# A change to a kernel

A Trainium2 kernel in raw Bass. Each change is traced through the code before it is run; then its result is given, and at the end why.

## The inputs

From the reference program:

~~~python
kernel_name = 'mk_audio_tower_d1_tok_audfeat768_r4_e9f6dd'
~~~

The reference program's inputs, by name, type and shape:

~~~text
x: float32 [8, 1024, 192]
L0_tok_w: float32 [192, 1]
L0_tok_b: float32 [1]
L0_attn_Wq: float32 [4, 192, 192]
L0_attn_bq: float32 [4, 192]
L0_attn_Wk: float32 [4, 192, 192]
L0_attn_bk: float32 [4, 192]
L0_attn_Wv: float32 [4, 192, 192]
L0_attn_bv: float32 [4, 192]
L0_attn_Wc: float32 [4, 192, 192]
L0_attn_bc: float32 [4, 192]
L0_attn_Wo: float32 [4, 192, 192]
L0_attn_bo: float32 [4, 192]
L0_attn_g1: float32 [4, 192]
L0_attn_b1: float32 [4, 192]
L0_attn_Wi: float32 [4, 192, 768]
L0_attn_bi: float32 [4, 768]
L0_attn_Wo2: float32 [4, 768, 192]
L0_attn_bo2: float32 [4, 192]
L0_attn_g2: float32 [4, 192]
L0_attn_b2: float32 [4, 192]
L0_ffn_enc_w: float32 [192, 64]
L0_ffn_enc_b: float32 [64]
L0_ffn_sw_w: float32 [64, 8]
L0_ffn_sw_b: float32 [8]
L0_ffn_w1: float32 [8, 192, 64]
L0_ffn_b1: float32 [8, 64]
L0_ffn_w2: float32 [8, 64, 192]
L0_ffn_b2: float32 [8, 192]
~~~

## The kernel

This version passes the check below. Parts that the changes do not touch are left out, as marked.

~~~python
from contextlib import ExitStack
import concourse.bass as bass
from concourse import mybir
ALU = mybir.AluOpType
ACT = mybir.ActivationFunctionType
F32 = mybir.dt.float32
BF16 = mybir.dt.bfloat16
I32 = mybir.dt.int32
AX = mybir.AxisListType
B, N, D = 8, 1024, 192
KEEP = int(round(N * 0.7))
L, H, DH = 4, 12, 16
F = 768
R, E = 64, 8
LN_EPS, BLOCK_EPS = 1e-5, 1e-12
T = 6
P = 120
S = T * P
HALF = S // 2
MT = 2
# ... lines 21 to 26 stand in the diff
SLOTS = STEPS + B + 1
Q_PARTS = (0, 0, 0, 1, 1, 2)
K_PARTS = (0, 1, 2, 0, 1, 0)
# ... lines 30 to 36 stand in the diff
def kept(t):
    return P if t < FULL else LAST
class Tally:
    def __init__(self, sem, before=0):
        self.sem, self.before, self.count = sem, before, 0
    def add(self, instruction, by=1):
        instruction.then_inc(self.sem, by)
        self.count += by
# ... lines 45 to 62 stand in the diff
    link(nc.vector.tensor_tensor(spread[:], stats[:, :, 1], stats[:, :, 4], ALU.subtract))
# ... lines 64 to 70 left out
def sort_tokens(nc, x, tok_w, tok_b, scores_d, sorted_d, state_d):
    with ExitStack() as ctx:
        sb = lambda name, shape, dt=F32: ctx.enter_context(nc.sbuf_tensor("so_" + name, shape, dt))
# ... lines 74 to 82 left out
        before = sb("before", [128, 128])
# ... lines 84 to 107 left out
        moments = sem("moments")
# ... lines 109 to 167 left out
        def _(dve):
# ... lines 169 to 205 left out
            for b in range(B):
# ... lines 207 to 211 left out
                combine_stats(nc, dve, done, stats, mean_var, mean_gap, D).then_inc(moments, 1)
                dve.wait_ge(moments, b + 1)
                dve.wait_ge(rstd_ready, b + 1)
                for t in range(T):
                    xt = kept_x[:, b, t * D:(t + 1) * D]
# ... lines 217 to 237 stand in the diff
        sem = lambda name: ctx.enter_context(nc.semaphore("la_" + name))
        q_stack = sb("q_stack", [ROWS, H, S], BF16)
        k_stack = sb("k_stack", [ROWS, H, S], BF16)
# ... lines 241 to 244 left out
        resid = sb("resid", [P, T, D])
        x1 = sb("x1", [P, T, D])
        xT = sb("xT", [DM, MT, S])
        featT = sb("featT", [DM, MT, S])
        ctxt = sb("ctx", [P, T, D])
# ... lines 250 to 253 left out
        v_aug = sb("v_aug", [P, T, H, 32])
        o_sb = sb("o_sb", [128, HALF])
# ... lines 256 to 265 left out
        ident = sb("ident", [128, 128])
# ... lines 267 to 275 stand in the diff
        mean_gap = sb("mean_gap", [P, T])
        eps = sb("eps", [P, T])
# ... lines 278 to 285 stand in the diff
        ffn_loaded = sem("ffn_loaded")
        qk_loaded = sem("qk_loaded")
        c_loaded = sem("c_loaded")
        m_loaded = sem("m_loaded")
# ... lines 290 to 294 left out
        o_copied = sem("o_copied")
        bank_full = sem("bank_full")
        bank_free = sem("bank_free")
# ... lines 298 to 300 left out
        max_ready = sem("max_ready")
        moments1 = sem("moments1")
        moments2 = sem("moments2")
# ... lines 304 to 308 left out
        resid_mid = sem("resid_mid")
# ... lines 310 to 321 left out
        def job_base(n):
            return n * STEP_JOBS + PRO_JOBS
        @block.sync
        def _(sp):
# ... lines 326 to 351 left out
            def store_parts(operand, count):
                sp.wait_ge(parts_ready, count)
# ... lines 354 to 356 left out
            def load_stack(stack, operand, order, loaded):
# ... lines 358 to 363 stand in the diff
            store_parts(1, 2)
# ... lines 365 to 368 left out
            with sp.Fori(0, STEPS) as n:
                sp.wait_ge(pv_done, n * STEP_TILES + TILE_CREDIT)
                sp.wait_ge(parts_stored, 16 * 9 * (n + 1))
                load_stack(q_stack, 0, Q_PARTS, qk_loaded)
                load_stack(k_stack, 2, K_PARTS, qk_loaded)
# ... lines 374 to 392 stand in the diff
            sp.dma_start(state_d[STEPS - 1].rearrange("(p t) d -> p t d", t=T), x1[:]).then_inc(x_stored, 16)
            sp.wait_ge(x_stored, 16 * (STEPS + 1) + 1)
            sp.wait_ge(parts_stored, 16 * 9 * (STEPS + 1))
            sp.wait_ge(c_loaded, 16 * 12 * (STEPS + 1))
            sp.wait_ge(proj_loaded, 16 * N_PROJ * (STEPS + 1))
        @block.tensor
        def _(pe):
            def mm(out, a, b, start=True, stop=True):
# ... lines 401 to 407 stand in the diff
                    for half in range(2):
                        bank = take(ring)
                        for t in range(3):
                            last = nc.tensor.transpose(job_ps[0:DM, bank, t * P:(t + 1) * P],
                                                       src[:, half * 3 + t, m * DM:(m + 1) * DM], ident[0:P, 0:P])
                        last.then_inc(bank_full, 1)
# ... lines 414 to 428 left out
            def scores(kind, tile, unit, gh, kt, pair):
                g, half = divmod(gh, 2)
                pe.wait_ge(exp_done, unit - 1 + UNIT_CREDIT)
                ks, qs, rows = (d_stack, c_stack, KQ) if kind == COS else (k_stack, q_stack, ROWS)
                for j in (2 * pair, 2 * pair + 1):
                    h = g * GH + j
                    diagonal = kind == COS and kt // 3 == half
                    last = mm(score_ps[0:P, j, 0:HALF], ks[0:rows, h, kt * P:(kt + 1) * P],
                              qs[0:rows, h, half * HALF:(half + 1) * HALF], True, not diagonal)
                    if diagonal:
                        at = (kt % 3) * P
                        last = mm(score_ps[0:P, j, at:at + P], ident16[0:P, 0:P], minus_ident[0:P, 0:P], False, True)
                last.then_inc(scores_ready, 1)
            def values(tile, span, gh, kt):
# ... lines 443 to 452 stand in the diff
                bank = take(ring)
                pe.wait_ge(o_copied, copies)
                for t in range(3):
                    last = nc.tensor.transpose(job_ps[0:P, bank, t * 128:(t + 1) * 128], o_sb[:, t * P:(t + 1) * P], ident[:])
                last.then_inc(bank_full, 1)
            def max_tile(ring, i):
                if i is None:
                    return
                h, qt, half = i // (2 * T), (i // 2) % T, i % 2
                bank = take(ring)
                if half == 0:
                    out, keys = job_ps[0:P, bank, 0:HALF], k_stack[0:KQ, h, 0:HALF]
                else:
# ... lines 466 to 480 stand in the diff
                    if i == 0:
                        pe.wait_ge(bank_free, ring.before + ring.count - 1 + BANK_CREDIT)
                    for t in (2 * i, 2 * i + 1):
                        for k in range(MT):
                            last = mm(job_ps[0:P, bank, (t % 2) * D:(t % 2 + 1) * D], featT[:, k, t * P:(t + 1) * P],
                                      wo[:, k, :], k == 0, k == 1)
                    last.then_inc(bank_full, 1)
            def mlp_in(ring, i):
# ... lines 489 to 492 left out
                for k in range(MT):
                    last = mm(job_ps[:, bank, 0:HALF], wi[:, k, m * 128:(m + 1) * 128],
                              featT[:, k, half * HALF:(half + 1) * HALF], k == 0, k == 1)
                last.then_inc(bank_full, 1)
            def mlp_out(ring, i, n):
                pe.wait_ge(gelu_done, n + 1)
                bank = take(ring)
                for t in (2 * i, 2 * i + 1):
                    for k in range(FM):
# ... lines 502 to 508 stand in the diff
            project_cv(ring, 0)
# ... lines 510 to 512 left out
            turn_features(ring, c_tok)
# ... lines 514 to 553 stand in the diff
                                    turn_features(ring, ctxt)
                                if gh == 0 and kt == 5:
                                    pe.wait_ge(ffn_loaded, 16 * N_FFN * (n + 1))
# ... lines 557 to 564 stand in the diff
                            else:
# ... lines 566 to 568 left out
                                    project_t(ring, wq, kt - 2)
# ... lines 570 to 582 stand in the diff
            output_projection(ring)
            pe.wait_ge(normed1, T * (STEPS + 1))
# ... lines 585 to 590 left out
        def _(act):
# ... lines 592 to 598 stand in the diff
                            tile = n * STEP_TILES + (kind * SPANS + gh) * T + kt
                            unit = n * STEP_UNITS + ((kind * SPANS + gh) * T + kt) * 2
                            for pair in range(2):
                                act.wait_ge(scores_ready, unit + pair + 1)
                                if pair == 0:
                                    act.wait_ge(pv_done, tile - 2 + TILE_CREDIT)
                                nc.scalar.activation(prob[:, kt % 3, 2 * pair:2 * pair + 2, :],
                                                     score_ps[0:P, 2 * pair:2 * pair + 2, 0:HALF], ACT.Exp,
                                                     scale=-1.0 if kind == COS else 1.0).then_inc(exp_done, 1)
# ... lines 608 to 610 left out
        def _(dve):
            def full(ring):
                bank, use = ring.take()
                dve.wait_ge(bank_full, use)
                return bank
# ... lines 616 to 655 left out
            def unit_c(count):
                dve.wait_ge(c_norm_ready, count)
                view = c_tok[:, :, :].rearrange("p t (h d) -> p (t h) d", d=DH)
                nc.vector.tensor_tensor(view, view, c_norm[:, :, None].broadcast_to([P, T * H, DH]),
                                        ALU.mult).then_inc(c_unit, 1)
            def place_v(count):
                dve.wait_ge(pv_done, count)
                nc.vector.tensor_copy(v_aug[:, :, :, 0:DH].rearrange("p t h d -> p (t h) d"),
# ... lines 664 to 670 stand in the diff
                sums = job_ps[0:P, bank, 0:3 * 128].rearrange("p (t j c) -> p t j c", t=3, j=GH)
# ... lines 672 to 675 left out
                nc.vector.tensor_tensor(out, sums[:, :, :, 0:DH], recip[:, :, :, None].broadcast_to([P, 3, GH, DH]),
                                        ALU.mult).then_inc(bank_free, 1)
                dve.wait_ge(bank_free, ring.before + ring.count + BANK_CREDIT)
                if kind == DOT:
                    nc.vector.tensor_tensor(target, target, partial[:, :, :], ALU.add).then_inc(ctx_ready, 1)
            def take_rows(ring, moments):
                for i in range(3):
                    bank = full(ring)
                    nc.vector.tensor_tensor(x1[:, 2 * i:2 * i + 2, :],
                                            job_ps[0:P, bank, 0:2 * D].rearrange("p (t d) -> p t d", t=2),
                                            resid[:, 2 * i:2 * i + 2, :], ALU.add).then_inc(bank_free, 1)
                dve.wait_ge(bank_free, ring.before + ring.count + BANK_CREDIT)
                for t in range(T):
                    done.add(nc.vector.bn_stats(stats[:, t, :], x1[:, t, :]))
                dve.wait_ge(vec, done.now())
                combine_stats(nc, dve, done, stats, mean_var, mean_gap, D).then_inc(moments, 1)
            def norm_rows(moments, rstd_ready, normed, n):
                dve.wait_ge(moments, n + 1)
# ... lines 694 to 697 left out
            def take_max(ring, i):
                if i is None:
# ... lines 700 to 710 stand in the diff
                    dve.wait_ge(vec, done.now())
                    done.add(nc.vector.tensor_copy(max_part[:, 0:T, i, :], view(0)))
                    dve.wait_ge(vec, done.now())
# ... lines 714 to 724 stand in the diff
                nc.vector.tensor_scalar(hid[:, m, half * HALF:(half + 1) * HALF], job_ps[:, bank, 0:HALF],
                                        bi_col[:, m:m + 1], None, ALU.add).then_inc(bank_free, 1)
            done = Tally(vec)
            done.add(nc.vector.memset(v_aug[:], 0.0))
# ... lines 729 to 735 stand in the diff
            nc.vector.memset(max_part[:], 0.0).then_inc(x_stored, 1)
# ... lines 737 to 743 stand in the diff
            for m in range(MT):
# ... lines 745 to 753 left out
            split(16 * 6, ring.count + BANK_CREDIT)
# ... lines 755 to 779 stand in the diff
                            if kind == COS:
                                if gh == 0 and kt == 3:
                                    dve.wait_ge(ctx_ready, SPANS * n + 1)
                                    copy_turned(ring, featT)
                                if gh == 0 and kt == 5:
                                    dve.wait_ge(resid_in, n + 1)
                                    dve.wait_ge(x_stored, 16 * n + 1)
# ... lines 787 to 794 stand in the diff
                                    copy_turned(ring, featT, g1_col, b1_col)
                            else:
                                if gh == 0 and kt == 3:
                                    dve.wait_ge(resid_mid, n + 1)
                                    take_rows(ring, moments2)
                                if gh == 1 and kt in (2, 3):
                                    if kt == 2:
                                        dve.wait_ge(squares, n + 2)
# ... lines 803 to 806 left out
                                if gh == 2 and kt == 1:
                                    dve.wait_ge(parts_ready, 3 * n + 4)
# ... lines 809 to 815 stand in the diff
                                        split(16 * (9 * n + 15), ring.before + ring.count + BANK_CREDIT)
# ... lines 817 to 823 stand in the diff
            copy_turned(ring, featT)
            dve.wait_ge(resid_in, STEPS + 1)
            dve.wait_ge(x_stored, 16 * STEPS + 1)
            take_rows(ring, moments1)
            norm_rows(moments1, rstd1, normed1, STEPS)
            copy_turned(ring, featT, g1_col, b1_col)
            for i in range(2 * FM):
                take_hidden(ring, i)
            dve.wait_ge(resid_mid, STEPS + 1)
            take_rows(ring, moments2)
            norm_rows(moments2, rstd2, normed2, STEPS)
        @block.gpsimd
        def _(gp):
            order = Tally(pool)
            def after(instruction):
                gp.wait_ge(pool, order.add(instruction))
# ... lines 840 to 843 left out
            def root(moments, ready, n):
                gp.wait_ge(moments, n + 1)
# ... lines 846 to 879 left out
            order = Tally(pool, start + 5 * STEPS)
# ... lines 881 to 883 left out
            root(moments2, rstd2, STEPS)
            result(STEPS)
# ... lines 886 to 892 stand in the diff
        sem = lambda name: ctx.enter_context(nc.semaphore("ex_" + name))
# ... lines 894 to 909 left out
        total = sb("total", [P, T])
        prob = sb("prob", [P, T, E])
        prob_max = sb("prob_max", [P, T])
        first = sb("first", [P, E])
# ... lines 914 to 921 left out
# ... lines 922 to 928 stand in the diff
        bank_full = sem("bank_full")
        bank_free = sem("bank_free")
        vec = sem("vec")
        moments = sem("moments")
# ... lines 933 to 943 left out
        def _(sp):
# ... lines 945 to 953 left out
            for k in range(MT):
# ... lines 955 to 966 stand in the diff
# ... lines 967 to 969 left out
        def _(gp):
            nc.gpsimd.memset(ident[:], 0.0).then_inc(pool, 1)
            nc.gpsimd.memset(spread[:], 1.0).then_inc(pool, 1)
            for e in range(E):
                nc.gpsimd.memset(first[:, e:e + 1], float(E - e)).then_inc(consts, 1)
# ... lines 975 to 984 left out
            with gp.Fori(0, B) as b:
                gp.wait_ge(moments, b + 1)
# ... lines 987 to 990 left out
        def _(pe):
            def mm(out_, a, b_, start=True, stop=True):
                return nc.tensor.matmul(out_, a, b_, start=start, stop=stop)
# ... lines 994 to 1006 stand in the diff
                        bank = take()
                        for t in range(3):
                            last = nc.tensor.transpose(job_ps[0:DM, bank, t * P:(t + 1) * P],
                                                       y[:, half * 3 + t, m * DM:(m + 1) * DM], ident[0:P, 0:P])
                        last.then_inc(bank_full, 1)
# ... lines 1012 to 1045 left out
                for i in range(3):
                    bank = take()
                    for t in (2 * i, 2 * i + 1):
# ... lines 1049 to 1051 left out
                        last = mm(to, onehotT[:, t * P:(t + 1) * P], b2[:], False, True)
                    last.then_inc(bank_full, 1)
                assert ring.count == EX_JOBS
        @block.scalar
        def _(act):
# ... lines 1057 to 1074 stand in the diff
                def full():
                    bank, use = ring.take()
                    dve.wait_ge(bank_full, use)
                    return bank
# ... lines 1079 to 1091 left out
                for m in range(MT):
                    for half in range(2):
                        bank = full()
                        nc.vector.tensor_copy(yT[:, m, half * HALF:(half + 1) * HALF],
                                              job_ps[0:DM, bank, 0:HALF]).then_inc(bank_free, 1)
                for half in range(2):
                    bank = full()
                    nc.vector.tensor_scalar(encT[:, half * HALF:(half + 1) * HALF], job_ps[0:R, bank, 0:HALF],
                                            enc_b[:, 0:1], None, ALU.add).then_inc(bank_free, 1)
# ... lines 1101 to 1107 stand in the diff
                    for half in range(2):
                        bank = full()
# ... lines 1110 to 1125 left out
                for c in range(EC):
                    for half in range(2):
                        bank = full()
                        part = hid[:, c, half * HALF:(half + 1) * HALF]
                        nc.vector.tensor_tensor(part, part, job_ps[:, bank, 0:HALF], ALU.mult).then_inc(bank_free, 1)
                dve.wait_ge(out_stored, 32 * b + 1)
                for i in range(3):
                    bank = full()
                    for t in (2 * i, 2 * i + 1):
# ... lines 1135 to 1137 left out
                        if t % 2:
# ... lines 1139 to 1145 stand in the diff
    sorted_d = nc.dram_tensor("sorted_scratch", (B * N, D), F32, kind="Internal").ap()
    state_d = nc.dram_tensor("state_scratch", (SLOTS, S, D), F32, kind="Internal").ap()
# ... lines 1148 to 1177 left out
~~~

## The check

Each version is built for the chip and then run in the instruction-level simulator with its race detector on. The run must end, and the outputs must be finite and agree with the reference within bounds. A version can fail by a data race, a semaphore race, a deadlock, NaN or inf, wrong values, a read of memory that it has not written, or a refusal by the build. The simulator fills memory that was never written with NaN and refuses most reads of bytes that still belong to an earlier tile. The race detector takes semaphore waits and drains, with what follows from them, as order. Queue order serves between TensorE's matmuls and transposes, except in the row-tile case below; on another engine it does not order a compute instruction's write after an earlier compute instruction's read, whatever the distance. It also counts as data races, when nothing orders them, two engines on one PSUM bank and 32-partition quadrant, reads included; two matmuls from different row tiles of one tiling mode into one bank and quadrant; and two Pool instructions in which different Q7 cores both read or both write the same 16 partitions, the cores being counted from each operand's start partition. A wait on an engine's compute instruction covers its earlier compute instructions. Most reads of SBUF or PSUM bytes last written under another tensor's name are refused, padding included.

## Change 1, to the kernel above

~~~diff
--- before.py
+++ after.py
@@ -21,6 +21,7 @@
 DM = D // MT
 FM = F // 128
 XT = N // 128
+COS, DOT = 0, 1
 GROUPS, GH = 3, 4
 SPANS = GROUPS * 2
 STEPS = L * B
@@ -30,7 +31,7 @@
 KQ = len(Q_PARTS) * DH
 ROWS = KQ + 3
 MAX_TILES = H * T * 2
-MAX_PER_TILE = 5
+GROUP_TILES = GH * T * 2
 HIDDEN_AT = (0, 3, 5)
 LAST = (KEEP - 1) // T
 FULL = KEEP - LAST * T
@@ -45,18 +46,21 @@
         return self.before + self.count
     def now(self):
         return self.before + self.count
-def max_tile_at(gh, kt, i):
-    n = ((gh - 1) * T + kt) * MAX_PER_TILE + i
-    return n if gh and n < MAX_TILES else None
+def max_tile_at(kind, gh, kt, i):
+    if kind == COS:
+        n = ((gh - 2) * T + kt) * 4 + i
+        return n if gh >= 2 and i < 4 else None
+    n = 2 * GROUP_TILES + (gh * T + kt) * 3 + i
+    return n if n < 3 * GROUP_TILES and i < 3 else None
 def hidden_at(gh, kt):
     return ((gh - 2) * len(HIDDEN_AT) + HIDDEN_AT.index(kt)) if gh >= 2 and kt in HIDDEN_AT else None
 class Ring:
-    def __init__(self, before=0):
-        self.before, self.count = before, 0
+    def __init__(self, depth, before=0, bank=0):
+        self.depth, self.before, self.bank, self.count = depth, before, bank, 0
     def take(self):
         k = self.count
         self.count += 1
-        return k % 2, self.before + k + 1
+        return (self.bank + k) % self.depth, self.before + k + 1
 def combine_stats(nc, dve, done, stats, mean_var, spread, width):
     def link(instruction):
         dve.wait_ge(done.sem, done.add(instruction))
@@ -217,21 +221,31 @@
                     nc.vector.tensor_scalar(xt, xt, mean_var[:, t, 0:1], rstd[:, t:t + 1],
                                             ALU.subtract, ALU.mult).then_inc(normed, 1)
                 dve.wait_ge(normed, T * (b + 1))
-COS, DOT = 0, 1
 SPAN_UNITS = T * 2
 STEP_UNITS = 2 * SPANS * SPAN_UNITS
 STEP_TILES = 2 * SPANS * T
 STEP_SPANS = 2 * SPANS
 PRO_JOBS = 4 + T + 4 + 4 + 4
 TAIL_JOBS = 4 + 3 + 4 + FM * 2 + 3
-STEP_JOBS = PRO_JOBS + TAIL_JOBS + STEP_SPANS + MAX_TILES + 2
-COS_JOBS = 4 + 3 + 4 + 2 * FM + SPANS + MAX_TILES
-TURNED_MAX_JOBS = COS_JOBS + 2
-DOT_JOBS = TURNED_MAX_JOBS + 4 + T + 1 + 3
-UNIT_CREDIT, TILE_CREDIT, BANK_CREDIT = 2, 3, 2
-VEC_PRO, VEC_STEP = 18, 57
+STEP_JOBS = PRO_JOBS + TAIL_JOBS + STEP_SPANS + MAX_TILES + GROUPS
+MAX_DONE_AT = ((COS, 4, 0), (DOT, 0, 0), (DOT, 2, 4))
+MAX_TURNED_AT = ((COS, 4, 1), (DOT, 0, 1), (DOT, 2, 5))
+def jobs_at(kind, gh, kt):
+    n = sum(max_tile_at(kind, gh, kt, i) is not None for i in range(4)) + (kt == 2) + ((kind, gh, kt) in MAX_TURNED_AT)
+    if kind == COS:
+        n += {(0, 3): 4, (0, 5): 3, (1, 5): 4}.get((gh, kt), 0) + (hidden_at(gh, kt) is not None)
+    else:
+        n += {(0, 3): 1, (0, 4): 1, (0, 5): 1, (1, 2): 2, (1, 3): 2, (2, 1): 4, (4, 3): 2, (4, 4): 2}.get((gh, kt), 0)
+    return n
+def jobs_through(kind, gh, kt):
+    order = [(s, g, t) for s in (COS, DOT) for g in range(SPANS) for t in range(T)]
+    n = sum(jobs_at(*at) for at in order[:order.index((kind, gh, kt)) + 1])
+    return n + (4 + T if kind == DOT else 0)
+UNIT_CREDIT, TILE_CREDIT, OUT_CREDIT = 2, 3, 1
+BANKS = BANK_CREDIT = 3
+VEC_PRO, VEC_STEP = 18, 67
 N_PROJ, N_FFN = 9, 13
-assert STEP_JOBS % 2 == 0 and PRO_JOBS % 2 == 0
+assert STEP_JOBS % BANKS == 0 and jobs_through(DOT, SPANS - 1, T - 1) == STEP_JOBS
 def layers(nc, w, parts_d, state_d):
     with ExitStack() as ctx:
         sb = lambda name, shape, dt=F32: ctx.enter_context(nc.sbuf_tensor("la_" + name, shape, dt))
@@ -267,9 +281,9 @@
         ident16 = sb("ident16", [128, 128], BF16)
         minus_ident = sb("minus_ident", [128, 128], BF16)
         minus_half = sb("minus_half", [P, T * H])
-        neg_max = sb("neg_max", [P, 2, T * H])
-        max_part = sb("max_part", [P, T + 1, 3, H], BF16)
-        maxT = sb("maxT", [3 * H, S], BF16)
+        neg_max = sb("neg_max", [P, GROUPS, 2, T * GH])
+        max_part = sb("max_part", [P, 2 * T - 1, 3, GH], BF16)
+        maxT = sb("maxT", [3 * GH, GROUPS, S], BF16)
         recip = sb("recip", [P, 3, GH])
         stats = sb("stats", [P, T, 6])
         mean_var = sb("mean_var", [P, T, 2])
@@ -278,8 +292,8 @@
         rstd = sb("rstd", [P, T])
         c_norm = sb("c_norm", [P, T * H])
         score_ps = ctx.enter_context(nc.psum_tensor("la_score", [128, GH, 512], F32))
-        out_ps = ctx.enter_context(nc.psum_tensor("la_out", [128, 2, 512], F32))
-        job_ps = ctx.enter_context(nc.psum_tensor("la_job", [128, 2, 512], F32))
+        out_ps = ctx.enter_context(nc.psum_tensor("la_out", [128, 512], F32))
+        job_ps = ctx.enter_context(nc.psum_tensor("la_job", [128, BANKS, 512], F32))
         job16 = job_ps[:, :, :].bitcast(BF16)
         consts = sem("consts")
         proj_loaded = sem("proj_loaded")
@@ -358,6 +372,11 @@
                 for i, p in enumerate(order):
                     sp.dma_start(stack[i * DH:(i + 1) * DH, :, :],
                                  parts_d[operand, p].rearrange("(h d) s -> d h s", d=DH)).then_inc(loaded, 16)
+            def load_max(n, g):
+                sp.wait_ge(bank_free, job_base(n) + jobs_through(*MAX_TURNED_AT[g]) + BANK_CREDIT)
+                for i in range(3):
+                    sp.dma_start(q_stack[KQ + i:KQ + i + 1, g * GH:(g + 1) * GH, :],
+                                 maxT[i * GH:(i + 1) * GH, g, :]).then_inc(m_loaded, 16)
             load_projection(bass.ds(0, 1), bass.ds(STEPS, 1))
             load_mlp(bass.ds(0, 1), bass.ds(STEPS, 1))
             store_parts(0, 1)
@@ -374,19 +393,19 @@
                 sp.wait_ge(x_stored, 16 * n + 1)
                 sp.wait_ge(bank_free, job_base(n) + BANK_CREDIT)
                 load_projection(bass.ds(((n + 1) // B) % L, 1), bass.ds(slot_of_input(n + 1), 1))
-                sp.wait_ge(bank_free, job_base(n) + TURNED_MAX_JOBS + BANK_CREDIT)
-                for i in range(3):
-                    sp.dma_start(q_stack[KQ + i:KQ + i + 1, :, :], maxT[i * H:(i + 1) * H, :]).then_inc(m_loaded, 16)
+                load_max(n, 0)
+                load_max(n, 1)
                 store_parts(0, 3 * n + 4)
                 store_parts(1, 3 * n + 5)
                 sp.wait_ge(scores_ready, n * STEP_UNITS + STEP_UNITS // 2)
                 sp.wait_ge(parts_stored, 16 * (9 * n + 15))
                 load_stack(c_stack, 1, Q_PARTS, c_loaded)
                 load_stack(d_stack, 1, K_PARTS, c_loaded)
+                load_max(n, 2)
                 sp.wait_ge(x_out, n + 1)
                 sp.dma_start(state_d[bass.ds(slot_of_output(n), 1)].rearrange("a (p t) d -> p (a t) d", t=T),
                              x1[:]).then_inc(x_stored, 16)
-                sp.wait_ge(bank_free, job_base(n) + DOT_JOBS + BANK_CREDIT)
+                sp.wait_ge(bank_free, job_base(n) + jobs_through(DOT, 0, 5) + BANK_CREDIT)
                 load_mlp(bass.ds(n // B, 1), bass.ds(slot_of_input(n), 1))
                 store_parts(2, 3 * n + 6)
             sp.wait_ge(x_out, STEPS + 1)
@@ -401,7 +420,7 @@
                 return nc.tensor.matmul(out, a, b, start=start, stop=stop)
             def take(ring):
                 bank, use = ring.take()
-                pe.wait_ge(bank_free, use - 2 + BANK_CREDIT)
+                pe.wait_ge(bank_free, use)
                 return bank
             def turn_features(ring, src):
                 for m in range(MT):
@@ -443,10 +462,10 @@
                 g = gh // 2
                 pe.wait_ge(exp_done, 2 * tile + 2 + UNIT_CREDIT)
                 if kt == 0:
-                    pe.wait_ge(o_copied, span - 1 + BANK_CREDIT)
+                    pe.wait_ge(o_copied, span + OUT_CREDIT)
                 rows = kept(kt)
                 for j in range(GH):
-                    last = mm(out_ps[32 * j:32 * j + 32, gh % 2, 0:HALF], v_aug[0:rows, kt, g * GH + j, :],
+                    last = mm(out_ps[32 * j:32 * j + 32, 0:HALF], v_aug[0:rows, kt, g * GH + j, :],
                               prob[0:rows, kt % 3, j, :], kt == 0, kt == T - 1)
                 last.then_inc(pv_done, 1)
             def turn_out(ring, copies):
@@ -466,15 +485,14 @@
                     out = job_ps[0:P, bank, 0:3 * LAST]
                     keys = k_stack[0:KQ, h, HALF:S].rearrange("p (t k) -> p t k", t=3)[:, :, 0:LAST]
                 mm(out, q_stack[0:KQ, h, qt * P:(qt + 1) * P], keys).then_inc(bank_full, 1)
-            def turn_max(ring):
-                for half in range(2):
-                    bank = take(ring)
-                    for t in range(3):
-                        q = half * 3 + t
-                        last = nc.tensor.transpose(job16[0:6 * H, bank, t * P:(t + 1) * P],
-                                                   max_part[:, q:q + 2, :, :].rearrange("p t a h -> p (t a h)"),
-                                                   ident16[0:P, 0:P])
-                    last.then_inc(bank_full, 1)
+            def turn_max(ring, count):
+                bank = take(ring)
+                pe.wait_ge(max_ready, count)
+                for t in range(T):
+                    last = nc.tensor.transpose(job16[0:3 * GH * T, bank, t * P:(t + 1) * P],
+                                               max_part[:, t:t + T, :, :].rearrange("p t a h -> p (t a h)"),
+                                               ident16[0:P, 0:P])
+                last.then_inc(bank_full, 1)
             def output_projection(ring):
                 for i in range(3):
                     bank = take(ring)
@@ -502,7 +520,7 @@
                         last = mm(job_ps[0:P, bank, (t % 2) * D:(t % 2 + 1) * D], hid[:, k, t * P:(t + 1) * P],
                                   wo2[:, k, :], k == 0, k == FM - 1)
                 last.then_inc(bank_full, 1)
-            ring = Ring(0)
+            ring = Ring(BANKS)
             pe.wait_ge(consts, 1)
             pe.wait_ge(proj_loaded, 16 * N_PROJ)
             turn_features(ring, x_in)
@@ -514,40 +532,43 @@
             for m in range(MT):
                 project_t(ring, wk, m)
             assert ring.count == PRO_JOBS
+            pe.wait_ge(c_loaded, 16 * 12)
+            for pair in range(2):
+                scores(COS, 0, pair, 0, 0, pair)
             with pe.Fori(0, STEPS) as n:
-                ring = Ring(job_base(n))
+                ring = Ring(BANKS, job_base(n), PRO_JOBS % BANKS)
                 for kind in (COS, DOT):
                     if kind == COS:
-                        pe.wait_ge(c_loaded, 16 * 12 * (n + 1))
                         pe.wait_ge(v_ready, n + 1)
                     else:
-                        pe.wait_ge(max_ready, n + 1)
-                        turn_max(ring)
                         pe.wait_ge(proj_loaded, 16 * N_PROJ * (n + 2))
                         turn_features(ring, x_in)
                         project_cv(ring, n)
-                        pe.wait_ge(m_loaded, 16 * 3 * (n + 1))
                     for gh in range(SPANS):
                         span = n * STEP_SPANS + kind * SPANS + gh
                         for kt in range(T):
                             tile = n * STEP_TILES + (kind * SPANS + gh) * T + kt
                             unit = n * STEP_UNITS + ((kind * SPANS + gh) * T + kt) * 2
-                            if kind == COS and gh == 1 and kt == 0:
+                            if kind == DOT and gh % 2 == 0 and kt == 0:
+                                pe.wait_ge(m_loaded, 16 * 3 * (GROUPS * n + gh // 2 + 1))
+                            if kind == COS and gh == 2 and kt == 0:
                                 pe.wait_ge(qk_loaded, 16 * 12 * (n + 1))
-                            scores(kind, tile, unit, gh, kt, 0)
-                            if kind == COS:
-                                max_tile(ring, max_tile_at(gh, kt, 0))
-                            scores(kind, tile, unit + 1, gh, kt, 1)
-                            if kind == COS:
-                                max_tile(ring, max_tile_at(gh, kt, 1))
+                            first = kind == COS and gh == 0 and kt == 0
+                            if not first:
+                                scores(kind, tile, unit, gh, kt, 0)
+                            max_tile(ring, max_tile_at(kind, gh, kt, 0))
+                            if not first:
+                                scores(kind, tile, unit + 1, gh, kt, 1)
+                            max_tile(ring, max_tile_at(kind, gh, kt, 1))
                             if kt:
                                 values(tile - 1, span, gh, kt - 1)
                             elif gh:
                                 values(tile - 1, span - 1, gh - 1, T - 1)
-                            if kind == COS:
-                                max_tile(ring, max_tile_at(gh, kt, 2))
+                            max_tile(ring, max_tile_at(kind, gh, kt, 2))
+                            if (kind, gh, kt) in MAX_TURNED_AT:
+                                turn_max(ring, GROUPS * n + MAX_TURNED_AT.index((kind, gh, kt)) + 1)
                             if kt == 2:
-                                turn_out(ring, span + BANK_CREDIT)
+                                turn_out(ring, span + OUT_CREDIT)
                             if kind == COS:
                                 if gh == 0 and kt == 3:
                                     pe.wait_ge(ctx_ready, SPANS * n + 1)
@@ -557,8 +578,7 @@
                                     output_projection(ring)
                                 if hidden_at(gh, kt) is not None:
                                     mlp_in(ring, hidden_at(gh, kt))
-                                max_tile(ring, max_tile_at(gh, kt, 3))
-                                max_tile(ring, max_tile_at(gh, kt, 4))
+                                max_tile(ring, max_tile_at(kind, gh, kt, 3))
                                 if gh == 1 and kt == 5:
                                     pe.wait_ge(normed1, T * (n + 1))
                                     turn_features(ring, x1)
@@ -570,13 +590,18 @@
                                 if gh == 2 and kt == 1:
                                     pe.wait_ge(c_unit, n + 2)
                                     turn_features(ring, c_tok)
-                                if gh == 3 and kt in (3, 4):
+                                if gh == 4 and kt in (3, 4):
                                     project_t(ring, wk, kt - 3)
+                            assert ring.count == jobs_through(kind, gh, kt), (kind, gh, kt, ring.count)
+                    if kind == DOT:
+                        pe.wait_ge(c_loaded, 16 * 12 * (n + 2))
+                        for pair in range(2):
+                            scores(COS, 0, (n + 1) * STEP_UNITS + pair, 0, 0, pair)
                     last_tile = n * STEP_TILES + (kind + 1) * SPANS * T - 1
                     values(last_tile, n * STEP_SPANS + (kind + 1) * SPANS - 1, SPANS - 1, T - 1)
                 assert ring.count == STEP_JOBS
-            ring = Ring(job_base(STEPS))
-            turn_out(ring, STEP_SPANS * STEPS + BANK_CREDIT)
+            ring = Ring(BANKS, job_base(STEPS), PRO_JOBS % BANKS)
+            turn_out(ring, STEP_SPANS * STEPS + OUT_CREDIT)
             pe.wait_ge(ctx_ready, SPANS * STEPS + 1)
             turn_features(ring, ctxt)
             pe.wait_ge(ffn_loaded, 16 * N_FFN * (STEPS + 1))
@@ -592,7 +617,7 @@
             with act.Fori(0, STEPS) as n:
                 for kind in (COS, DOT):
                     if kind == DOT:
-                        act.wait_ge(bank_free, job_base(n) + COS_JOBS + BANK_CREDIT)
+                        act.wait_ge(bank_free, job_base(n) + jobs_through(COS, SPANS - 1, T - 1) + BANK_CREDIT)
                         nc.scalar.activation(hid[:], hid[:], ACT.Gelu).then_inc(gelu_done, 1)
                     for gh in range(SPANS):
                         for kt in range(T):
@@ -664,7 +689,7 @@
                                       v_next[:, :, :].rearrange("p t (h d) -> p (t h) d", d=DH)).then_inc(v_ready, 1)
             def copy_out(span, gh):
                 dve.wait_ge(pv_done, (span + 1) * T + TILE_CREDIT)
-                nc.vector.tensor_copy(o_sb[:], out_ps[:, gh % 2, 0:HALF]).then_inc(o_copied, 1)
+                nc.vector.tensor_copy(o_sb[:], out_ps[:, 0:HALF]).then_inc(o_copied, 1)
             def add_out(ring, kind, gh, count):
                 g, half = divmod(gh, 2)
                 bank = full(ring)
@@ -700,11 +725,11 @@
                     return
                 h, qt, half = i // (2 * T), (i // 2) % T, i % 2
                 bank = full(ring)
-                at = qt * H + h
-                nc.vector.tensor_reduce(neg_max[:, half, at:at + 1], job_ps[0:P, bank, 0:HALF if half == 0 else 3 * LAST],
+                g, at = h // GH, qt * GH + h % GH
+                nc.vector.tensor_reduce(neg_max[:, g, half, at:at + 1], job_ps[0:P, bank, 0:HALF if half == 0 else 3 * LAST],
                                         AX.X, ALU.max, negate=True).then_inc(bank_free, 1)
-            def split_max():
-                view = lambda i: neg_max[:, i, :].rearrange("p (t h) -> p t h", h=H)
+            def split_max(g):
+                view = lambda i: neg_max[:, g, i, :].rearrange("p (t h) -> p t h", h=GH)
                 dve.wait_ge(bank_free, ring.before + ring.count + BANK_CREDIT)
                 done.add(nc.vector.tensor_tensor(view(0), view(0), view(1), ALU.min))
                 for i in range(2):
@@ -714,11 +739,9 @@
                     done.add(nc.vector.tensor_tensor(view(0), view(0), max_part[:, 0:T, i, :], ALU.subtract))
                 dve.wait_ge(vec, done.now())
                 nc.vector.tensor_copy(max_part[:, 0:T, 2, :], view(0)).then_inc(max_ready, 1)
-            def take_turned_max(ring):
-                for half in range(2):
-                    bank = full(ring)
-                    nc.vector.tensor_copy(maxT[:, half * HALF:(half + 1) * HALF],
-                                          job16[0:3 * H, bank, 0:HALF]).then_inc(bank_free, 1)
+            def take_turned_max(ring, g):
+                bank = full(ring)
+                nc.vector.tensor_copy(maxT[:, g, :], job16[0:3 * GH, bank, 0:S]).then_inc(bank_free, 1)
             def take_hidden(ring, i):
                 m, half = divmod(i, 2)
                 bank = full(ring)
@@ -729,7 +752,7 @@
             dve.wait_ge(vec, done.now())
             nc.vector.memset(v_aug[:, :, :, DH:DH + 1], 2.0).then_inc(bank_free, BANK_CREDIT)
             nc.vector.memset(k_stack[KQ:ROWS, :, :], 1.0).then_inc(pv_done, TILE_CREDIT)
-            nc.vector.memset(o_sb[:], 1.0).then_inc(o_copied, BANK_CREDIT)
+            nc.vector.memset(o_sb[:], 1.0).then_inc(o_copied, OUT_CREDIT)
             nc.vector.memset(ctxt[:], 0.0).then_inc(exp_done, UNIT_CREDIT)
             dve.wait_ge(exp_done, UNIT_CREDIT)
             done.add(nc.vector.memset(recip[:], 1.0))
@@ -737,7 +760,7 @@
             dve.wait_ge(x_stored, 1)
             dve.wait_ge(consts, 1)
             dve.wait_ge(proj_loaded, 16 * N_PROJ)
-            ring = Ring(0)
+            ring = Ring(BANKS)
             copy_turned(ring, xT)
             take_cv(ring)
             dve.wait_ge(squares, 1)
@@ -755,25 +778,25 @@
             place_v(TILE_CREDIT)
             assert ring.count == PRO_JOBS and done.count == VEC_PRO, done.count
             with dve.Fori(0, STEPS) as n:
-                ring = Ring(job_base(n))
+                ring = Ring(BANKS, job_base(n), PRO_JOBS % BANKS)
                 done = Tally(vec, n * VEC_STEP + VEC_PRO)
                 for kind in (COS, DOT):
                     if kind == DOT:
-                        split_max()
-                        take_turned_max(ring)
                         copy_turned(ring, xT)
                         dve.wait_ge(parts_ready, 3 * n + 3)
                         take_cv(ring)
                     for gh in range(SPANS):
                         span = n * STEP_SPANS + kind * SPANS + gh
                         for kt in range(T):
-                            if kind == COS:
-                                take_max(ring, max_tile_at(gh, kt, 0))
-                                take_max(ring, max_tile_at(gh, kt, 1))
+                            if (kind, gh, kt) in MAX_DONE_AT:
+                                split_max(MAX_DONE_AT.index((kind, gh, kt)))
+                            take_max(ring, max_tile_at(kind, gh, kt, 0))
+                            take_max(ring, max_tile_at(kind, gh, kt, 1))
                             if kt == 0 and gh:
                                 copy_out(span - 1, gh - 1)
-                            if kind == COS:
-                                take_max(ring, max_tile_at(gh, kt, 2))
+                            take_max(ring, max_tile_at(kind, gh, kt, 2))
+                            if (kind, gh, kt) in MAX_TURNED_AT:
+                                take_turned_max(ring, MAX_TURNED_AT.index((kind, gh, kt)))
                             if kt == 2:
                                 before_kind, before_gh = (kind, gh - 1) if gh else (1 - kind, SPANS - 1)
                                 add_out(ring, before_kind, before_gh, span)
@@ -787,8 +810,7 @@
                                     take_rows(ring, moments1)
                                 if hidden_at(gh, kt) is not None:
                                     take_hidden(ring, hidden_at(gh, kt))
-                                take_max(ring, max_tile_at(gh, kt, 3))
-                                take_max(ring, max_tile_at(gh, kt, 4))
+                                take_max(ring, max_tile_at(kind, gh, kt, 3))
                                 if gh == 1 and kt == 3:
                                     norm_rows(moments1, rstd1, normed1, n)
                                 if gh == 1 and kt == 5:
@@ -809,7 +831,7 @@
                                     copy_turned(ring, opT_view)
                                     split(16 * (9 * n + 12), ring.before + ring.count + BANK_CREDIT)
                                     norm_rows(moments2, rstd2, normed2, n)
-                                if gh == 3 and kt in (3, 4):
+                                if gh == 4 and kt in (3, 4):
                                     dve.wait_ge(parts_ready, 3 * n + 5)
                                     take_operand(ring, kt - 3, bk_col, 1.0)
                                     if kt == 4:
@@ -817,7 +839,7 @@
                     copy_out(n * STEP_SPANS + (kind + 1) * SPANS - 1, SPANS - 1)
                 place_v((n + 1) * STEP_TILES + TILE_CREDIT)
                 assert ring.count == STEP_JOBS and done.count == VEC_STEP, done.count
-            ring = Ring(job_base(STEPS))
+            ring = Ring(BANKS, job_base(STEPS), PRO_JOBS % BANKS)
             done = Tally(vec, STEPS * VEC_STEP + VEC_PRO)
             add_out(ring, DOT, SPANS - 1, 0)
             dve.wait_ge(ctx_ready, SPANS * STEPS + 1)
@@ -886,7 +908,8 @@
 EC = E * R // 128
 EX_JOBS = 4 + 2 + 1 + 2 + 2 * EC + 2 * EC + 3
 EX_VEC = 24
-assert EX_JOBS % 2 == 0
+EX_BANKS = 4
+assert EX_JOBS % EX_BANKS == 0
 def experts(nc, w, sorted_d, state_d, out):
     with ExitStack() as ctx:
         sb = lambda name, shape, dt=F32: ctx.enter_context(nc.sbuf_tensor("ex_" + name, shape, dt))
@@ -922,7 +945,7 @@
         eps = sb("eps", [P, T])
         rstd = sb("rstd", [P, T])
         minus_half = sb("minus_half", [P, T])
-        job_ps = ctx.enter_context(nc.psum_tensor("ex_job", [128, 2, 512], F32))
+        job_ps = ctx.enter_context(nc.psum_tensor("ex_job", [128, EX_BANKS, 512], F32))
         consts = sem("consts")
         w_loaded = sem("w_loaded")
         x_loaded = sem("x_loaded")
@@ -955,12 +978,12 @@
                 sp.dma_start(w1[:, k, :, :], w["ew1"][:, k * DM:(k + 1) * DM, :].rearrange("e p r -> p e r")
                              ).then_inc(w_loaded, 16)
             with sp.Fori(0, B) as b:
-                sp.wait_ge(bank_free, EX_JOBS * b + BANK_CREDIT)
+                sp.wait_ge(bank_free, EX_JOBS * b + EX_BANKS)
                 sp.dma_start(h[:], sorted_d.rearrange("(b n) d -> b n d", n=N)[bass.ds(b, 1), 0:S, :]
                              .rearrange("a (p t) d -> p (a t) d", t=T)).then_inc(x_loaded, 16)
                 sp.dma_start(attn[:], state_d[bass.ds(b + STEPS - B, 1)].rearrange("a (p t) d -> p (a t) d", t=T)
                              ).then_inc(x_loaded, 16)
-                sp.wait_ge(bank_free, EX_JOBS * (b + 1) + BANK_CREDIT)
+                sp.wait_ge(bank_free, EX_JOBS * (b + 1) + EX_BANKS)
                 sp.dma_start(out[bass.ds(b, 1), 0:LAST * T, :].rearrange("a (p t) d -> p (a t) d", t=T),
                              result[0:LAST, :, :]).then_inc(out_stored, 16)
                 sp.dma_start(out[bass.ds(b, 1), LAST * T:KEEP, :], result[LAST:LAST + 1, 0:FULL, :]
@@ -994,13 +1017,13 @@
             pe.wait_ge(w_loaded, 16 * (7 + MT))
             pe.wait_ge(consts, E + 3)
             with pe.Fori(0, B) as b:
-                ring = Ring(b * EX_JOBS)
+                ring = Ring(EX_BANKS, b * EX_JOBS)
                 def take():
                     bank, use = ring.take()
-                    pe.wait_ge(bank_free, use - 2 + BANK_CREDIT)
+                    pe.wait_ge(bank_free, use)
                     return bank
                 def copied():
-                    pe.wait_ge(bank_free, ring.before + ring.count + BANK_CREDIT)
+                    pe.wait_ge(bank_free, ring.before + ring.count + EX_BANKS)
                 pe.wait_ge(normed, T * (b + 1))
                 for m in range(MT):
                     for half in range(2):
@@ -1057,18 +1080,18 @@
             with act.Fori(0, B) as b:
                 act.wait_ge(logits_ready, b + 1)
                 nc.scalar.activation(prob[:], logit[:], ACT.Exp).then_inc(exp_done, 1)
-                act.wait_ge(bank_free, b * EX_JOBS + 7 + 2 * EC + BANK_CREDIT)
+                act.wait_ge(bank_free, b * EX_JOBS + 7 + 2 * EC + EX_BANKS)
                 nc.scalar.activation(hid[:], hid[:], ACT.Gelu).then_inc(gelu_done, 1)
         @block.vector
         def _(dve):
-            nc.vector.memset(total[:], 0.0).then_inc(bank_free, BANK_CREDIT)
+            nc.vector.memset(total[:], 0.0).then_inc(bank_free, EX_BANKS)
             nc.vector.memset(top[:], 0.0).then_inc(out_stored, 1)
             dve.wait_ge(out_stored, 1)
-            dve.wait_ge(bank_free, BANK_CREDIT)
+            dve.wait_ge(bank_free, EX_BANKS)
             dve.wait_ge(w_loaded, 16 * (7 + MT))
             dve.wait_ge(consts, E + 3)
             with dve.Fori(0, B) as b:
-                ring = Ring(b * EX_JOBS)
+                ring = Ring(EX_BANKS, b * EX_JOBS)
                 done = Tally(vec, b * EX_VEC)
                 def link(instruction):
                     dve.wait_ge(vec, done.add(instruction))
@@ -1101,7 +1124,7 @@
                 bank = full()
                 nc.vector.tensor_tensor(logit[:], job_ps[0:P, bank, 0:T * E].rearrange("p (t e) -> p t e", e=E),
                                         sw_b[:, None, :].broadcast_to([P, T, E]), ALU.add).then_inc(bank_free, 1)
-                dve.wait_ge(bank_free, ring.before + ring.count + BANK_CREDIT)
+                dve.wait_ge(bank_free, ring.before + ring.count + EX_BANKS)
                 link(nc.vector.tensor_reduce(top[:], logit[:], AX.X, ALU.max))
                 nc.vector.tensor_tensor(logit[:], logit[:], by_expert(top), ALU.subtract).then_inc(logits_ready, 1)
                 for c in range(EC):
@@ -1139,7 +1162,7 @@
                             row.then_inc(bank_free, 1)
                         else:
                             done.add(row)
-                dve.wait_ge(bank_free, ring.before + ring.count + BANK_CREDIT)
+                dve.wait_ge(bank_free, ring.before + ring.count + EX_BANKS)
                 assert ring.count == EX_JOBS and done.count == EX_VEC, done.count
 def audio_tower(nc, w, out):
     scores_d = nc.dram_tensor("scores_scratch", (B * XT, 128), F32, kind="Internal").ap()
~~~

### Trace

1. Hunks in diff order.
- Constants: `COS, DOT` move up; `MAX_PER_TILE` becomes `GROUP_TILES`; `max_tile_at` takes a kind; `Ring` gains depth and start bank.
- Counts: `STEP_JOBS`, `jobs_at`, `jobs_through`, `MAX_DONE_AT`, `MAX_TURNED_AT`, `OUT_CREDIT = 1`, `BANKS = BANK_CREDIT = 3`, `VEC_STEP = 67`.
- Buffers: `neg_max`, `max_part`, `maxT` split by head group; `out_ps` one bank; `job_ps` three.
- Sync: `load_max` for each group; the third call sits after the c loads.
- Tensor: `take`, `values`, `turn_max`, max tiles also in DOT, first COS scores issued early, `wk` projection moved to gh 4.
- Scalar: Gelu wait from `jobs_through`.
- Vector: `copy_out`, `take_max`, `split_max(g)`, `take_turned_max(ring, g)`, max tiles also in DOT.
- Experts: four banks and `EX_BANKS` credits.

2. Banks. `score_ps` 4 + `out_ps` 1 + `job_ps` 3 = 8, exactly the PSUM. Job k waits for `bank_free` >= k+1; with 3 credits, that is k-2 frees, so job k-3, the last user of the bank, is free. PRO_JOBS = 22 and 22 % 3 = 1, which is the start bank of the loop. STEP_JOBS = 22+26+12+144+3 = 207 = 3*69, so rotation carries over every trip.

3. Does `jobs_through` reach 207? COS: 4+3+4 table, 12 hidden, 6 turn_out, 96 max, 1 turned max = 119+7 = 126. DOT: 10 at the start, 48 max, 6 turn_out, 2 turned, 3+4+4+4 = 15 in the table, so 81. 126+81 = 207. The build assert holds.

4. Group maxima. COS gives tiles 0..95 at gh 2..5; DOT gives 96..143 for gh*6+kt < 16, the last at (2,3). `split_max` at (COS,4,0), (DOT,0,0), (DOT,2,4) follows tiles 47, 95 and 143. One split makes 1+4 counted instructions; two more splits add 10, and 57+10 = 67. Reuse of `max_part` by the next group follows `take_turned_max`, whose `full(ring)` waits on the transposes that read it.

5. `turn_max`: t runs 0..5, slices t:t+6 end at row 11 of 11. The output is 72 partitions, 720 bf16 = 1440 bytes in a 2048-byte bank, each start a multiple of 240 bytes. The rows 0..11 are (a, h) of tile t, which `load_max` reads as `maxT[i * GH:(i + 1) * GH, g, :]`. Rows 6..10 come from `memset(max_part[:], 0.0)`. Clean.

6. `out_ps` with one bank: span s starts on `o_copied` >= s+1, one credit plus copies of spans 0..s-1. `copy_out` waits for `pv_done` of the whole span. PE and VectorE therefore never meet in that bank.

7. Can the sync queue block? `load_max(n, 0)` needs the job at (COS,4,1), `load_max(n, 1)` the one at (DOT,0,1); PE first needs group 1 at DOT gh 2. `store_parts(1, 3 * n + 5)` needs the split at DOT (2,1), and `load_max(n, 2)` the job at (2,5), before PE waits at gh 4. The c loads precede it, so `c_loaded` reaches 16*12*(n+2) before the early scores at the end of the step. No cycle.

8. Early scores: prologue units 0 and 1, then units (n+1)*STEP_UNITS and +1; `first` skips exactly those. They use `exp_done` as before. The sync wait for STEP_UNITS // 2 scores still covers all COS reads of `c_stack`.

9. The job order must be the same on both queues, since each `full(ring)` matches only a number. Where do the new DOT max tiles fall among other jobs? PE, DOT gh 0: at kt 3 the three max jobs come first, then the `else` branch. The lines with the `mlp_out` calls (566 to 568) are left out. However, each `mlp_out` takes one bank, and `assert ring.count == jobs_through(kind, gh, kt)` with `(0, 3): 1, (0, 4): 1, (0, 5): 1` forces one other job at each of these kt. So the PE order for kt 3, 4, 5 is M M M O0, M M M O1, M M M O2.

10. VectorE, same place: `if gh == 0 and kt == 3:` then `take_rows(ring, moments2)`, unchanged, which takes three consecutive jobs. At kt 3 it takes M M M through `take_max`, then O0, M, M as rows. Before the change no max tile stood in DOT, so O0 O1 O2 were consecutive.

11. Numbers: jobs through (DOT,0,2) in a step are 126+10+9+1 turned+1 turn_out = 147. PE then fills 147..149 with max tiles 105..107, 150 with O0, 151..153 with 108..110, 154 with O1, 155..157 with 111..113, 158 with O2. VectorE takes 147..149 as max, 150, 151, 152 as rows, 153..155 as tiles 108..110, 156..158 as 111..113. Thus `x1[:, 2:6, :]` becomes attention score columns plus `resid`; O1 and O2 are reduced into `neg_max` instead.

12. Is another failure met sooner? VectorE blocks at job 152 until PE passes the second max tile of kt 4; PE needs there only `exp_done`, `bank_free` (freed as taken) and the Gelu, none of which waits on VectorE beyond that. Both queues have 12 jobs over kt 3..5, so counts realign and both asserts on 207 pass. Every read follows `bank_full`, so no race comes of it.

13. Are columns 360..383, read by `take_rows` from a 360-wide max tile, ever written? The three consecutive `output_projection` jobs at (COS,0,5) wrote 0:384 of all three banks earlier in the same step. The data is stale but finite. A wrong `neg_max` only shifts the softmax of group 2 by modest amounts, so overflow is unlikely.

14. Remaining places. `wk` at gh 4 matches on both queues, as do (1,2), (1,3) and (2,1). COS (0,3), (0,5), (1,5) have no max tiles in between, as those start at gh 2. Experts: EX_JOBS = 28 = 4*7, credits and waits all turned to `EX_BANKS`.

15. Weighing: the mismatch of `take_rows` with the spread `mlp_out` jobs is certain on every schedule, in step 0 and after. It corrupts four of six token columns of the layer output with finite numbers. Overflow in the exponent is a distant second. The forecast is finite output far from the reference.

Verdict before the run: it gives wrong values (chance of passing: 4 in 100).

### Result

The version produced NaN or inf.

~~~text
NonfiniteError: la_recip has 1920 nonfinite elements, 8.333333333333332%
~~~

## Trying a fix

Steps 9 to 11 found this fault. The message fits it: `la_recip` broadcast over `DH` is 23040 elements, and 1920 equal 120 reciprocals, consistent with one head of one query tile whose misread maximum made `Exp` sums vanish. `take_rows` must take each row job where `mlp_out` issues it.

~~~diff
--- before.py
+++ after.py
@@ -704,10 +704,12 @@
                 if kind == DOT:
                     nc.vector.tensor_tensor(target, target, partial[:, :, :], ALU.add).then_inc(ctx_ready, 1)
-            def take_rows(ring, moments):
-                for i in range(3):
+            def take_rows(ring, moments, rows=(0, 1, 2)):
+                for i in rows:
                     bank = full(ring)
                     nc.vector.tensor_tensor(x1[:, 2 * i:2 * i + 2, :],
                                             job_ps[0:P, bank, 0:2 * D].rearrange("p (t d) -> p t d", t=2),
                                             resid[:, 2 * i:2 * i + 2, :], ALU.add).then_inc(bank_free, 1)
+                if rows[-1] != 2:
+                    return
                 dve.wait_ge(bank_free, ring.before + ring.count + BANK_CREDIT)
                 for t in range(T):
@@ -817,7 +819,8 @@
                                     copy_turned(ring, featT, g1_col, b1_col)
                             else:
-                                if gh == 0 and kt == 3:
-                                    dve.wait_ge(resid_mid, n + 1)
-                                    take_rows(ring, moments2)
+                                if gh == 0 and kt in (3, 4, 5):
+                                    if kt == 3:
+                                        dve.wait_ge(resid_mid, n + 1)
+                                    take_rows(ring, moments2, (kt - 3,))
                                 if gh == 1 and kt in (2, 3):
                                     if kt == 2:
~~~

VectorE now takes three maxima and one row job at each of kt 3, 4 and 5, so jobs 150, 154 and 158 reach `x1` and tiles 108 to 113 reach `neg_max`. Statistics follow the third row, before `norm_rows` at gh 2. The counts of 207 jobs and 67 increments stay. The remaining risk is a race or ordering slip in left-out lines that the NaN hid; a pass is likely. Chance of passing: 85 in 100.

The patched version passed the check.

The pass confirms that taking each row job at its own kt restores the order and removes the nonfinite reciprocals; it does not show which misread maximum produced them, and the patched version was not run on a chip. The patch cures the fault and gives up no part of the change; the moments still follow all three rows. It relies on the `mlp_out` positions that step 9 derived from the build assert for left-out lines. No other printed place needs mending.

## Why change 1 failed

The deciding rule is the code's own job numbering: `bank_full` carries only a count, so both queues must take the jobs of a ring in one order. Before the change, the three `mlp_out` jobs had no max tile between them.

The likely route to a vanished sum is job 155. PE's tile 111 writes `3 * LAST` = 357 columns, but VectorE reads `0:HALF` = 360, as tile 110. Earlier users of that bank, 152 and 149, are odd tiles of 357 columns too; 146 is `turn_out`, 384 columns of unnormalised sums. Taken as a maximum for head 9, query tile 1, such sums would, if large enough, drive every `ACT.Exp` there to zero. Those values were not printed; O1 or O2 as a maximum could do the same at tiles 0 or 2.

On a chip. It would compute from the same wrong banks, since the counts match; whether its result would be inf is not run.

The trace in hindsight. Steps 9 to 11 found the mismatch; steps 13 and 15 turned it into the wrong class. Step 13 says "A wrong `neg_max` only shifts the softmax of group 2 by modest amounts, so overflow is unlikely". It bounded no value and looked only at overflow. A maximum far too large underflows a whole row of exponentials, and the reciprocal then divides by zero.

It also examined only columns 360..383 of `take_rows`, as if both misread tiles were 360 wide. Job 152 is tile 109, whose writer stops after 357 columns, so there 357..383 are stale. Once odd and even tiles change places, 357..359 matter: `job_ps[0:P, bank, 0:HALF if half == 0 else 3 * LAST]` against `out = job_ps[0:P, bank, 0:3 * LAST]`. Walking a misread bank back through its earlier jobs would have reached the raw `turn_out` sums.

That the stale data were finite did not make them harmless.

To carry over. When jobs are interleaved into a shared ring matched only by count, replay both queues' order. If they differ, follow each misread bank, including columns its writer leaves stale, into the exponent and the reciprocal, for underflow as well as overflow.
